# A change to a kernel

A Trainium2 kernel in raw Bass. Each change is traced through the code before it is run; then its result is given, and at the end why.

## The inputs

From the reference program:

~~~python
kernel_name = 'mk_adj_preln_d1_adj_r2_53883b'
_drawn_inputs = setup_inputs
def setup_inputs(seed: int=0):
    np.random.seed(seed)
    _w = jnp.asarray
    def _rec_inputs():
        import jax
        import jax.numpy as jnp
        _gk = jax.random.key(seed)
        x = 8.953e-05 + 1 * jax.random.normal(jax.random.fold_in(_gk, 1), (5000, 64), jnp.float32)
        _w = (1.0 + jnp.arange(5000, dtype=jnp.float32)) ** (-0.5)
        _w = _w / _w.mean()
        _pij = jnp.clip(0.0032 * _w[:, None] * _w[None, :], 0.0, 1.0)
        _a = jax.random.uniform(jax.random.fold_in(_gk, 2), (5000, 5000)) < _pij
        _a = jnp.logical_or(_a, jnp.eye(5000, dtype=bool))
        _af = _a.astype(jnp.float32)
        _af = _af * jax.random.uniform(jax.random.fold_in(_gk, 3), (5000, 5000), jnp.float32, 0.05, 1)
        adj = _af
        return (x, adj)
    x, adj = _rec_inputs()
    def _L0_gnn_setup():
        import jax, jax.numpy as jnp
        import numpy as np
        N = 5000
        F = 64
        H = 64
        EPS = 1e-07
        key = jax.random.key(seed)
        k1, k2, k3, k4, k5 = jax.random.split(key, 5)
        x = jax.random.normal(k1, (N, F), dtype=jnp.float32)
        adj_matrix = jax.random.uniform(k2, (N, N), dtype=jnp.float32)
        num_neighbors = jax.random.uniform(k3, (N,), dtype=jnp.float32)
        fc_w = jax.random.normal(k4, (H, 2 * F), dtype=jnp.float32) / np.sqrt(2 * F)
        fc_b = jax.random.normal(k5, (H,), dtype=jnp.float32) * 0.01
        return {'x': x, 'adj_matrix': adj_matrix, 'num_neighbors': num_neighbors, 'fc_w': fc_w, 'fc_b': fc_b}
    _L0_gnn_all = _L0_gnn_setup()
    _L0_gnn_in = {k: v for k, v in _L0_gnn_all.items() if k in ('num_neighbors', 'fc_w', 'fc_b')}
    del _L0_gnn_all
    return {'x': x, 'adj': adj, 'L0_gnn_num_neighbors': _L0_gnn_in['num_neighbors'], 'L0_gnn_fc_w': _L0_gnn_in['fc_w'], 'L0_gnn_fc_b': _L0_gnn_in['fc_b']}
def setup_inputs(seed=0):
    import zlib
    import numpy as np
    out = dict(_drawn_inputs(seed))
    spreads = {}
    factors = {}
    for name, (base, spread) in spreads.items():
        noise = np.random.default_rng([zlib.crc32(name.encode()), seed]).standard_normal(out[name].shape)
        drawn = base * np.exp(spread * noise) if base else spread * noise
        out[name] = jnp.asarray(drawn.astype(out[name].dtype))
    for name, factor in factors.items():
        out[name] = (out[name] * factor).astype(out[name].dtype)
    return out
~~~

## The kernel

This version passes the check below. Lines that stand in the diff are not repeated here, as marked.

~~~python
from contextlib import ExitStack
import numpy as np
import concourse.bass as bass
from concourse import mybir
# ... lines 5 to 320 stand in the diff
                dve.wait_ge(ln_dve, LN_OPS * part + 2)
                nc.vector.tensor_tensor(h_sb[:, t0:t1, :], x_sb[:, t0:t1, :], bcast(mean[:, t0:t1]),
                                        ALU.subtract).then_inc(ln_dve, 1)
# ... lines 324 to 330 stand in the diff
            def normalize(part):
                t0, t1 = PARTS[part]
# ... lines 333 to 479 stand in the diff
    x = np.ascontiguousarray(x)
    n, f = x.shape
    whole = n // P * P
    order = np.concatenate([np.arange(whole).reshape(P, whole // P).T.ravel(), np.arange(whole, n)])
    adj_t = np.asarray(adj)[order][:, order].T
    arrays = {"x": x}
    for g, (first, tiles, _) in enumerate(GROUPS):
        part = adj_t[:, first * P:(first + tiles) * P]
        arrays[f"adj_group{g}"] = np.ascontiguousarray(np.pad(part, ((0, 0), (0, -part.shape[1] % ALIGN))))
    arrays["num_neighbors"] = np.ascontiguousarray(L0_gnn_num_neighbors)
    arrays["fc_t"] = np.ascontiguousarray(np.asarray(L0_gnn_fc_w).T)
    arrays["fc_b"] = np.ascontiguousarray(L0_gnn_fc_b)
    nc = _bacc.Bacc("TRN2", target_bir_lowering=False, num_devices=1)
    ap = {k: nc.dram_tensor(k, v.shape, mybir.dt.from_np(v.dtype), kind="ExternalInput").ap() for k, v in arrays.items()}
    out = nc.dram_tensor("out", (n, f), F32, kind="ExternalOutput").ap()
    gnn_layer(nc, ap["x"], [ap[f"adj_group{g}"] for g in range(len(GROUPS))], ap["num_neighbors"], ap["fc_t"],
              ap["fc_b"], out)
    r = _run(nc, [arrays], core_ids=[0])
    return r.results[0]["out"]
~~~

## The check

Each version is built for the chip and then run in the instruction-level simulator with its race detector on. The run must end, and the outputs must be finite and agree with the reference within bounds. A version can fail by a data race, a semaphore race, a deadlock, NaN or inf, wrong values, a read of memory that it has not written, or a refusal by the build. The simulator fills memory that was never written with NaN and refuses most reads of bytes that still belong to an earlier tile.

## Change 1, to the kernel above

~~~diff
--- before.py
+++ after.py
@@ -5,316 +5,222 @@
 ALU = mybir.AluOpType
 ACT = mybir.ActivationFunctionType
 F32 = mybir.dt.float32
-F32R = mybir.dt.float32r
 AX_X = mybir.AxisListType.X
-P = 128
-BANK = 512
-BANK_TILES = BANK // P
-RAW = 7
-PLAIN = 4
-SPLITS = RAW - 1
-EXTRA = 3
-HALVES = 3
-PEEL = (10, 24, 10)
-LAST = 1
-ROUND = 8
+LANES = 128
+BLOCK = 512
+RUN = BLOCK // LANES
+HALF = 64
+SLOTS = 4
 LN_EPS = 1e-5
 DIV_EPS = 1e-7
-GROUPS = [(0, 16, 0), (16, 16, 4), (32, 8, 2)]
-ALIGN = 64
+P = 1
+GROUPS = [(0, 2048, 0), (2048, 2048, 2), (4096, 904, 4)]
+ALIGN = 1
 def gnn_layer(nc, x, adj_groups, num_neighbors, fc_t, fc_b, out):
     N, F = x.shape
-    CH = N // P
-    REM = N - CH * P
+    assert F == HALF
+    CH = N // LANES
+    REM = N - CH * LANES
     TILES = CH + 1
-    assert 0 < REM <= 32 and TILES % ROUND == 0 and all((CH - k - LAST) % RAW == 0 for k in PEEL) and 2 * F == P
+    FULL = CH // RUN
+    TAIL_RUN = CH - FULL * RUN
+    TAIL0 = FULL * BLOCK
+    REM0 = CH * LANES
+    assert 0 < REM <= 32 and TAIL_RUN == RUN - 1 and TILES % (2 * RUN) == 0
     G = len(GROUPS)
-    assert sum(g[1] for g in GROUPS) == TILES
-    WIDE = GROUPS[0][1] * P
-    ROUNDS = TILES // ROUND
-    REM_AT = 7
-    SUMS_AT = HALVES - 1
-    TRANSPOSE_AT = {1 + 3 * r: r for r in range(ROUNDS)}
-    HT_AT = {c + HALVES: r for c, r in TRANSPOSE_AT.items()}
-    SELF_AT = {c + 2: r for c, r in TRANSPOSE_AT.items()}
-    SELF_OUT_AT = {c + HALVES: r for c, r in SELF_AT.items()}
-    NEIGHBOR_AT = [{}, {5: 0, 14: 1}, {2: 2, 5: 3}]
-    FINISH_AT = [{c + HALVES: r for c, r in k.items()} for k in NEIGHBOR_AT]
-    def cols(g):
-        t0, tiles, _ = GROUPS[g]
-        return t0 * P, min(N, (t0 + tiles) * P) - t0 * P
+    BANKS = TILES // (2 * RUN)
+    LAST_W = N - (2 * BANKS - 1) * BLOCK
+    WIDE = max(g[1] for g in GROUPS)
     def banks(g):
-        w = cols(g)[1]
-        return [(GROUPS[g][2] + b, b * BANK, min(BANK, w - b * BANK)) for b in range(-(-w // BANK))]
-    def plain(n, s):
-        return s == PLAIN or (isinstance(n, int) and n < EXTRA)
-    def split_index(q, s):
-        return q * SPLITS + s - (s > PLAIN) - EXTRA
-    def half_slot(s):
-        return (s - (s > PLAIN)) % HALVES
-    def half_slot_free(n, s):
-        last = [s - d for d in range(1, RAW + 1) if (s - d) % RAW != PLAIN and half_slot((s - d) % RAW) == half_slot(s)][0]
-        return n + (last - s) + 1
+        first, w, b0 = GROUPS[g]
+        return range(b0, b0 + -(-w // (2 * BLOCK)))
+    def sides(g, b):
+        first, w, _ = GROUPS[g]
+        c = b * 2 * BLOCK - first
+        return [(0, c, min(BLOCK, w - c)), (1, c + BLOCK, min(BLOCK, w - c - BLOCK))]
+    LOADS = []
+    for g in range(G):
+        for m in range(FULL + 1):
+            n = RUN if m < FULL else TAIL_RUN
+            step = RUN if g < G - 1 else (2 if m < FULL else 1)
+            LOADS += [(g, m, i, min(n, i + step)) for i in range(0, n, step)]
+    FIRST_LOAD = [[ld[0] for ld in LOADS].index(g) for g in range(G)]
+    REM_AFTER = [4, FIRST_LOAD[1] + 1, FIRST_LOAD[2] + 1]
+    PREPARE_AFTER = {FIRST_LOAD[0] + 3 + b: b for b in range(BANKS)}
+    SELF_AFTER = {FIRST_LOAD[1] + 2 * b: b for b in range(2)}
+    SELF_AFTER |= {FIRST_LOAD[2] + 2 + 4 * b: b + 2 for b in range(3)}
+    NEIGHBOR_AFTER = {FIRST_LOAD[1] + 1 + 2 * b: b for b in range(2)}
+    NEIGHBOR_AFTER |= {FIRST_LOAD[2] + 4 + 4 * b: b + 2 for b in range(2)}
+    PARTS = [(0, 2 * RUN), (2 * RUN, TILES)]
+    LN_OPS = 9
     with ExitStack() as ctx:
         def sb(name, shape, dt=F32):
             return ctx.enter_context(nc.sbuf_tensor(name, shape, dt))
         def sem(name):
             return ctx.enter_context(nc.semaphore(name))
-        raw = [sb(f"raw{s}", [P, WIDE]) for s in range(RAW)]
-        hi = [sb(f"hi{s}", [P, WIDE], F32R) for s in range(HALVES)]
-        lo = [sb(f"lo{s}", [P, WIDE], F32R) for s in range(HALVES)]
+        raw = [sb(f"raw{s}", [LANES, RUN * WIDE]) for s in range(SLOTS)]
         adj_rem = sb("adj_rem", [REM, WIDE])
-        x_sb = sb("x_sb", [P, TILES, F])
-        h_sb = sb("h_sb", [P, TILES, F])
-        square = sb("square", [P, TILES, F])
-        self_sb = sb("self_sb", [P, TILES, F])
-        h_parts = sb("h_parts", [P, TILES, 2, F], F32R)
-        w_split = [sb(f"w_split{s}", [P, 2 * F], F32R) for s in range(RAW)]
-        w_plain = {s: sb(f"w_plain{s}", [P, 2 * F]) for s in (*range(EXTRA), PLAIN)}
-        w_rem = sb("w_rem", [REM, 2 * F])
-        ht = [sb(f"ht{i}", [F + 1, ROUND * P]) for i in range(2)]
-        sums = sb("sums", [P, WIDE])
-        prod = sb("prod", [P, ROUND * F])
-        w_self = sb("w_self", [F + 1, F])
+        x_sb = sb("x_sb", [LANES, TILES, F])
+        h_sb = sb("h_sb", [LANES, TILES, F])
+        out_sb = sb("out_sb", [LANES, TILES, F])
+        ht = sb("ht", [LANES, BANKS, BLOCK])
+        rnn_bc = sb("rnn_bc", [LANES, BANKS, BLOCK])
+        sums = [sb(f"sums{i}", [LANES, BLOCK]) for i in range(2)]
+        nn = sb("nn", [2 * BANKS, BLOCK])
+        rnn = sb("rnn", [2 * BANKS, BLOCK])
+        pick = sb("pick", [2 * BANKS, 2 * BANKS, HALF])
+        w_self = sb("w_self", [2 * F, F])
         w_nbr = sb("w_nbr", [2 * F, F])
-        nn = sb("nn", [P, TILES])
-        rnn = sb("rnn", [P, TILES])
-        ident = sb("ident", [P, P])
-        mean = sb("mean", [P, TILES])
-        var = sb("var", [P, TILES])
-        std = sb("std", [P, TILES])
-        rstd = sb("rstd", [P, TILES])
-        psum = [ctx.enter_context(nc.psum_tensor(f"bank{b}", [P, BANK], F32)) for b in range(8)]
-        T_BANKS, S_BANK = (2, 3), 0
-        PIECES = [(0, 8, 1), (8, 16, 1), (16, 24, 0), (24, 32, 1), (32, 36, 0), (36, 40, 1)]
-        END = 4
-        assert (G * CH - 1) % RAW == PLAIN
+        bias = sb("bias", [1, F])
+        bias_run = sb("bias_run", [1, RUN, F])
+        ones = sb("ones", [1, LANES])
+        ident = sb("ident", [LANES, LANES])
+        mean = sb("mean", [LANES, TILES])
+        var = sb("var", [LANES, TILES])
+        std = sb("std", [LANES, TILES])
+        rstd = sb("rstd", [LANES, TILES])
+        warm = sb("warm", [LANES, 1])
+        acc = [ctx.enter_context(nc.psum_tensor(f"acc{b}", [LANES, BLOCK], F32)) for b in range(BANKS)]
+        turned = ctx.enter_context(nc.psum_tensor("turned", [LANES, BLOCK], F32))
+        y = [ctx.enter_context(nc.psum_tensor(f"y{s}", [LANES, 2, RUN, F], F32)) for s in range(2)]
         x_cleared = sem("x_cleared")
         x_loaded = [sem("x_loaded_first"), sem("x_loaded_rest")]
         nn_cleared = sem("nn_cleared")
         nn_loaded = sem("nn_loaded")
         weights_loaded = sem("weights_loaded")
-        raw_loaded = [sem(f"raw_loaded{s}") for s in range(RAW)]
+        loaded = [sem(f"loaded{s}") for s in range(SLOTS)]
         rem_loaded = sem("rem_loaded")
         ln_dve = sem("ln_dve")
         ln_act = sem("ln_act")
         ident_cleared = sem("ident_cleared")
         ident_ready = sem("ident_ready")
-        ones_ready = sem("ones_ready")
-        h_hi_done = sem("h_hi_done")
-        h_lo_done = sem("h_lo_done")
-        plain_cleared = sem("plain_cleared")
-        rem_ready = sem("rem_ready")
-        staged = sem("staged")
-        hi_done = sem("hi_done")
-        lo_done = sem("lo_done")
-        pe_done = sem("pe_done")
-        rem_done = sem("rem_done")
-        ht_transposed = sem("ht_transposed")
-        ht_copied = sem("ht_copied")
-        self_summed = sem("self_summed")
-        self_copied = sem("self_copied")
-        sums_copied = sem("sums_copied")
-        y_ready = sem("y_ready")
-        combine = sem("combine")
-        bank_done = sem("bank_done")
-        last_sums_copied = sem("last_sums_copied")
-        rem_stored = sem("rem_stored")
+        warm_ready = sem("warm_ready")
+        pad_cleared = sem("pad_cleared")
+        small_ready = sem("small_ready")
+        rnn_chain = sem("rnn_chain")
+        load_used = sem("load_used")
+        rem_used = sem("rem_used")
+        turned_done = sem("turned_done")
+        turned_copied = sem("turned_copied")
+        spread_done = sem("spread_done")
+        spread_copied = sem("spread_copied")
+        scaled = sem("scaled")
+        y_done = sem("y_done")
         out_ready = sem("out_ready")
         stored = sem("stored")
-        rnn_chain = sem("rnn_chain")
-        table_loaded = sem("table_loaded")
-        LN_OPS = 8
-        PARTS = [(0, ROUND), (ROUND, TILES)]
-        x_main = x[0:CH * P, :].rearrange("(p t) f -> p t f", t=CH)
-        nn_main = num_neighbors[0:CH * P].rearrange("(p t) -> p t", t=CH)
-        nn_rem = num_neighbors[CH * P:N].rearrange("(p t) -> p t", t=1)
-        out_main = out[0:CH * P, :].rearrange("(p t) f -> p t f", t=CH)
-        bias_row = fc_b.rearrange("(a f) -> a f", a=1)
+        rem_stored = sem("rem_stored")
+        def h_of(t):
+            b, s, i = t // (2 * RUN), t // RUN % 2, t % RUN
+            return 2 * RUN * b + 2 * i + s
+        def runs(v, r):
+            return v.rearrange("(p i) f -> p (i f)", i=r)
         def bcast(v):
-            return v.unsqueeze(2).to_broadcast([P, v.shape[1], F])
-        def steps(eng, g, step, between=None):
-            def written_out(c):
-                n = g * CH + c
-                step(c, n, n // RAW, n % RAW)
-            for c in range(PEEL[g]):
-                written_out(c)
-                if between is not None:
-                    between(c)
-            with eng.Fori(0, (CH - PEEL[g] - LAST) // RAW) as it:
-                for j in range(RAW):
-                    c0 = PEEL[g] + j
-                    n0 = g * CH + c0
-                    step(it * RAW + c0, it * RAW + n0, it + n0 // RAW, n0 % RAW)
-            for c in range(CH - LAST, CH):
-                written_out(c)
-        def started(n, back):
-            return not isinstance(n, int) or n >= back
+            return v.unsqueeze(2).to_broadcast([LANES, v.shape[1], F])
         block = ctx.enter_context(nc.Block())
         @block.sync
         def _(sp):
-            def load(g):
-                w = cols(g)[1]
-                def step(c, n, q, s):
-                    if started(n, RAW):
-                        if not plain(n - RAW, s):
-                            sp.wait_ge(lo_done, split_index(q - 1, s) + 1)
-                        else:
-                            sp.wait_ge(pe_done, n - RAW + 1)
-                    k0 = c * P
-                    sp.dma_start(raw[s][:, 0:w], adj_groups[g][bass.ds(k0, P), 0:w]).then_inc(raw_loaded[s], 16)
-                return step
+            def load(n):
+                g, m, i0, i1 = LOADS[n]
+                w = GROUPS[g][1]
+                if n >= SLOTS:
+                    sp.wait_ge(load_used, n - SLOTS + 1)
+                r = RUN if m < FULL else TAIL_RUN
+                rows = runs(adj_groups[g][m * BLOCK:m * BLOCK + r * LANES, 0:w], r)
+                sp.dma_start(raw[n % SLOTS][:, 0:(i1 - i0) * w], rows[:, i0 * w:i1 * w]).then_inc(loaded[n % SLOTS], 16)
             def load_rem(g):
-                w = cols(g)[1]
+                w = GROUPS[g][1]
                 if g:
-                    sp.wait_ge(rem_done, g)
-                sp.dma_start(adj_rem[:, 0:w], adj_groups[g][CH * P:N, 0:w]).then_inc(rem_loaded, 16)
-            def store(t0, t1):
-                n_rows = min(t1, CH) - t0
-                sp.dma_start(out_main[:, t0:t0 + n_rows, :], self_sb[:, t0:t0 + n_rows, :]).then_inc(stored, 16)
-            sp.dma_start(x_sb[:, 0:ROUND, :], x_main[:, 0:ROUND, :]).then_inc(x_loaded[0], 16)
-            sp.dma_start(x_sb[:, ROUND:CH, :], x_main[:, ROUND:CH, :]).then_inc(x_loaded[1], 16)
+                    sp.wait_ge(rem_used, g)
+                sp.dma_start(adj_rem[:, 0:w], adj_groups[g][REM0:N, 0:w]).then_inc(rem_loaded, 16)
+            for m in range(2):
+                sp.dma_start(x_sb[:, RUN * m:RUN * (m + 1), :].rearrange("p t f -> p (t f)"),
+                             runs(x[m * BLOCK:(m + 1) * BLOCK, :], RUN)).then_inc(x_loaded[0], 16)
+            load(0)
+            sp.dma_start(x_sb[:, RUN * 2:RUN * FULL, :].rearrange("p (m i) f -> p m (i f)", i=RUN),
+                         x[2 * BLOCK:TAIL0, :].rearrange("(m p i) f -> p m (i f)", p=LANES, i=RUN)
+                         ).then_inc(x_loaded[1], 16)
+            sp.dma_start(x_sb[:, RUN * FULL:CH, :].rearrange("p t f -> p (t f)"),
+                         runs(x[TAIL0:REM0, :], TAIL_RUN)).then_inc(x_loaded[1], 16)
             sp.wait_ge(x_cleared, 1)
-            sp.dma_start(x_sb[0:REM, CH, :], x[CH * P:N, :]).then_inc(x_loaded[1], 16)
-            def between(g):
-                def other(c):
-                    if c == REM_AT - 2:
-                        load_rem(g)
-                    if g == 0 and c == RAW - 1:
-                        load_small()
-                return other
-            def load_small():
-                sp.wait_ge(table_loaded, 1)
-                sp.dma_start(nn[:, 0:CH], nn_main).then_inc(nn_loaded, 16)
-                sp.dma_start(nn[0:REM, CH:TILES], nn_rem).then_inc(nn_loaded, 16)
-                sp.dma_start(w_self[0:F, :], fc_t[0:F, :]).then_inc(weights_loaded, 16)
-                sp.dma_start(w_self[F:F + 1, :], bias_row).then_inc(weights_loaded, 16)
-                sp.dma_start(w_nbr[0:F, :], fc_t[F:2 * F, :]).then_inc(weights_loaded, 16)
-                sp.dma_start(w_nbr[F:2 * F, :], fc_t[F:2 * F, :]).then_inc(weights_loaded, 16)
-            for g in range(G):
-                steps(sp, g, load(g), between(g))
-                if g:
-                    t0, tiles, _ = GROUPS[g - 1]
-                    sp.wait_ge(out_ready, 2 * g)
-                    store(t0, t0 + tiles)
-            for k in range(END, len(PIECES)):
-                sp.wait_ge(out_ready, k + 1)
-                store(PIECES[k][0], PIECES[k][1])
-            sp.wait_ge(stored, 16 * (G - 1 + len(PIECES) - END))
+            sp.dma_start(x_sb[0:REM, CH, :], x[REM0:N, :]).then_inc(x_loaded[1], 16)
+            load(1)
+            sp.wait_ge(nn_cleared, 1)
+            sp.dma_start(nn[0:2 * BANKS - 1, :],
+                         num_neighbors[0:N - LAST_W].rearrange("(m n) -> m n", n=BLOCK)).then_inc(nn_loaded, 16)
+            sp.dma_start(nn[2 * BANKS - 1:2 * BANKS, 0:LAST_W],
+                         num_neighbors[N - LAST_W:N].rearrange("(m n) -> m n", m=1)).then_inc(nn_loaded, 16)
+            for s in range(2):
+                sp.dma_start(w_self[s * F:(s + 1) * F, :], fc_t[0:F, :]).then_inc(weights_loaded, 16)
+                sp.dma_start(w_nbr[s * F:(s + 1) * F, :], fc_t[F:2 * F, :]).then_inc(weights_loaded, 16)
+            sp.dma_start(bias[:], fc_b.rearrange("(a f) -> a f", a=1)).then_inc(weights_loaded, 16)
+            load_rem(0)
+            for n in range(2, len(LOADS)):
+                load(n)
+                if n in (FIRST_LOAD[1] - 2, FIRST_LOAD[2] - 2):
+                    load_rem(LOADS[n][0] + 1)
+            sp.wait_ge(out_ready, BANKS)
+            sp.dma_start(out[REM0:N, :], out_sb[0:REM, CH, :]).then_inc(rem_stored, 16)
+            sp.wait_ge(rem_stored, 16)
         @block.gpsimd
         def _(pool):
             nc.gpsimd.memset(ident[:], 0.0).then_inc(ident_cleared, 1)
             pool.wait_ge(ident_cleared, 1)
             nc.gpsimd.affine_select(out=ident[:], in_=ident[:], compare_op=ALU.not_equal, fill=1.0, base=0,
-                                    pattern=[[-1, P]], channel_multiplier=1).then_inc(ident_ready, 1)
-            pool.wait_ge(plain_cleared, len(w_plain) + 1)
-            pool.wait_ge(h_hi_done, 1)
-            pool.wait_ge(h_lo_done, 1)
-            def step(c, n, q, s):
-                if started(n, RAW):
-                    pool.wait_ge(pe_done, n - RAW + 1)
-                if not plain(n, s):
-                    nc.gpsimd.tensor_copy(w_split[s][:].rearrange("p (a b f) -> p a b f", a=1, b=2),
-                                          h_parts[:, bass.ds(c, 1), :, :]).then_inc(staged, 1)
-                else:
-                    nc.gpsimd.tensor_copy(w_plain[s][:, 0:F].rearrange("p (a f) -> p a f", a=1),
-                                          h_sb[:, bass.ds(c, 1), :]).then_inc(staged, 1)
-            def rest_of_h(c):
-                if c == ROUND - 1:
-                    pool.wait_ge(h_hi_done, 2)
-                    pool.wait_ge(h_lo_done, 2)
-                    nc.gpsimd.tensor_copy(w_rem[:, 0:F], h_sb[0:REM, CH, :]).then_inc(rem_ready, 1)
-            for g in range(G):
-                steps(pool, g, step, rest_of_h if g == 0 else None)
+                                    pattern=[[-1, LANES]], channel_multiplier=1).then_inc(ident_ready, 1)
         @block.scalar
         def _(act):
-            act.wait_ge(nn_cleared, 1)
-            nc.scalar.activation(std[:, 0:1], nn[:, 0:1], ACT.Sqrt).then_inc(table_loaded, 1)
-            def high(g):
-                w = cols(g)[1]
-                def step(c, n, q, s):
-                    if plain(n, s):
-                        return
-                    act.wait_ge(raw_loaded[s], 16 * q + 16)
-                    free = half_slot_free(n, s)
-                    if not isinstance(free, int) or free > 0:
-                        act.wait_ge(pe_done, free)
-                    nc.scalar.activation(hi[half_slot(s)][:, 0:w], raw[s][:, 0:w], ACT.Copy).then_inc(hi_done, 1)
-                return step
+            act.wait_ge(warm_ready, 1)
+            nc.scalar.activation(std[:, 0:1], warm[:], ACT.Sqrt)
             def ln_square(part):
                 t0, t1 = PARTS[part]
                 act.wait_ge(ln_dve, LN_OPS * part + 3)
-                nc.scalar.activation(square[:, t0:t1, :], h_sb[:, t0:t1, :], ACT.Square).then_inc(ln_act, 1)
+                nc.scalar.activation(out_sb[:, t0:t1, :], h_sb[:, t0:t1, :], ACT.Square).then_inc(ln_act, 1)
             def ln_std(part):
                 t0, t1 = PARTS[part]
                 act.wait_ge(ln_dve, LN_OPS * part + 5)
                 nc.scalar.activation(std[:, t0:t1], var[:, t0:t1], ACT.Sqrt).then_inc(ln_act, 1)
-            def split_h(part):
-                t0, t1 = PARTS[part]
-                act.wait_ge(ln_dve, LN_OPS * (part + 1))
-                nc.scalar.activation(h_parts[:, t0:t1, 0, :], h_sb[:, t0:t1, :], ACT.Copy).then_inc(h_hi_done, 1)
-            def copy_ht(r):
-                for i, b in enumerate(T_BANKS):
-                    act.wait_ge(ht_transposed, 2 * r + i + 1)
-                    if r >= 2 and i == 0:
-                        act.wait_ge(self_summed, r - 1)
-                    nc.scalar.activation(ht[r % 2][0:F, i * BANK:(i + 1) * BANK], psum[b][0:F, :],
-                                         ACT.Copy).then_inc(ht_copied, 1)
-            def copy_sums(g):
-                if g:
-                    act.wait_ge(y_ready, 2 * g)
+            def copy_turned(b):
+                act.wait_ge(turned_done, b + 1)
+                nc.scalar.activation(ht[:, b, :], turned[:], ACT.Copy).then_inc(turned_copied, 1)
+            def copy_spread(b):
+                act.wait_ge(spread_done, b + 1)
+                nc.scalar.activation(rnn_bc[:, b, :], y[b % 2][:].rearrange("p h i f -> p (h i f)"),
+                                     ACT.Copy).then_inc(spread_copied, 1)
+            def store(g):
+                t0 = banks(g)[0] * 2 * RUN
+                act.wait_ge(out_ready, banks(g)[-1] + 1)
                 if g < G - 1:
-                    act.wait_ge(pe_done, CH * (g + 1))
+                    t1 = (banks(g)[-1] + 1) * 2 * RUN
+                    act.dma_start(out[t0 * LANES:t1 * LANES, :].rearrange("(m p i) f -> p m (i f)", p=LANES, i=RUN),
+                                  out_sb[:, t0:t1, :].rearrange("p (m i) f -> p m (i f)", i=RUN)).then_inc(stored, 16)
                 else:
-                    act.wait_ge(bank_done, 1)
-                for b, c0, w in banks(g)[:1 if g == G - 1 else None]:
-                    nc.scalar.activation(sums[:, c0:c0 + w], psum[b][:, 0:w], ACT.Copy).then_inc(sums_copied, 1)
-            ln_square(0)
-            ln_std(0)
-            split_h(0)
-            ln_square(1)
+                    t1 = RUN * FULL
+                    act.dma_start(runs(out[t0 * LANES:t1 * LANES, :], RUN),
+                                  out_sb[:, t0:t1, :].rearrange("p t f -> p (t f)")).then_inc(stored, 16)
+                    act.dma_start(runs(out[TAIL0:REM0, :], TAIL_RUN),
+                                  out_sb[:, t1:CH, :].rearrange("p t f -> p (t f)")).then_inc(stored, 16)
+            for part in range(2):
+                ln_square(part)
+                ln_std(part)
+            for b in range(BANKS):
+                copy_turned(b)
+                copy_spread(b)
             for g in range(G):
-                def between(c, g=g):
-                    if g == 0 and c in (3, 5):
-                        (ln_std, split_h)[c // 5](1)
-                    if g and c == SUMS_AT:
-                        copy_sums(g - 1)
-                    if g == 1 and c in HT_AT:
-                        copy_ht(HT_AT[c])
-                steps(act, g, high(g), between)
-            copy_sums(G - 1)
-            act.wait_ge(out_ready, len(PIECES))
-            act.dma_start(out[CH * P:N, :], self_sb[0:REM, CH, :]).then_inc(rem_stored, 16)
-            act.wait_ge(rem_stored, 16)
+                store(g)
+            act.wait_ge(stored, 16 * (G + 1))
         @block.vector
         def _(dve):
+            nc.vector.memset(warm[:], 1.0).then_inc(warm_ready, 1)
             nc.vector.memset(x_sb[:, CH, :], 0.0).then_inc(x_cleared, 1)
             nc.vector.memset(nn[:], 1.0).then_inc(nn_cleared, 1)
-            for i in range(2):
-                nc.vector.memset(ht[i][F:F + 1, :], 1.0).then_inc(ones_ready, 1)
-            for w in (*w_plain.values(), w_rem):
-                nc.vector.memset(w[:], 0.0).then_inc(plain_cleared, 1)
-            def low(g):
-                w = cols(g)[1]
-                def step(c, n, q, s):
-                    if plain(n, s):
-                        return
-                    dve.wait_ge(hi_done, split_index(q, s) + 1)
-                    i = half_slot(s)
-                    nc.vector.tensor_tensor(lo[i][:, 0:w], raw[s][:, 0:w], hi[i][:, 0:w].bitcast(F32),
-                                            ALU.subtract).then_inc(lo_done, 1)
-                return step
-            def invert_neighbors():
-                dve.wait_ge(nn_loaded, 32)
-                nc.vector.tensor_scalar(nn[:], nn[:], DIV_EPS, None, ALU.add).then_inc(rnn_chain, 1)
-                dve.wait_ge(rnn_chain, 1)
-                nc.vector.reciprocal(rnn[:], nn[:]).then_inc(rnn_chain, 1)
+            nc.vector.memset(ones[:], 1.0).then_inc(small_ready, 1)
+            nc.vector.memset(acc[BANKS - 1][HALF:LANES, LAST_W:BLOCK], 0.0).then_inc(pad_cleared, 1)
             def center(part):
                 t0, t1 = PARTS[part]
                 if part:
-                    dve.wait_ge(x_loaded[1], 32)
+                    dve.wait_ge(x_loaded[1], 48)
                 else:
-                    dve.wait_ge(x_loaded[0], 16)
+                    dve.wait_ge(x_loaded[0], 32)
                 nc.vector.tensor_reduce(mean[:, t0:t1], x_sb[:, t0:t1, :], AX_X, ALU.add).then_inc(ln_dve, 1)
                 dve.wait_ge(ln_dve, LN_OPS * part + 1)
                 nc.vector.tensor_scalar(mean[:, t0:t1], mean[:, t0:t1], 1.0 / F, None, ALU.mult).then_inc(ln_dve, 1)
@@ -324,7 +230,7 @@
             def variance(part):
                 t0, t1 = PARTS[part]
                 dve.wait_ge(ln_act, 2 * part + 1)
-                nc.vector.tensor_reduce(var[:, t0:t1], square[:, t0:t1, :], AX_X, ALU.add).then_inc(ln_dve, 1)
+                nc.vector.tensor_reduce(var[:, t0:t1], out_sb[:, t0:t1, :], AX_X, ALU.add).then_inc(ln_dve, 1)
                 dve.wait_ge(ln_dve, LN_OPS * part + 4)
                 nc.vector.tensor_scalar(var[:, t0:t1], var[:, t0:t1], 1.0 / F, LN_EPS, ALU.mult,
                                         ALU.add).then_inc(ln_dve, 1)
@@ -333,147 +239,140 @@
                 dve.wait_ge(ln_act, 2 * part + 2)
                 nc.vector.reciprocal(rstd[:, t0:t1], std[:, t0:t1]).then_inc(ln_dve, 1)
                 dve.wait_ge(ln_dve, LN_OPS * part + 6)
-                nc.vector.tensor_tensor(h_sb[:, t0:t1, :], h_sb[:, t0:t1, :], bcast(rstd[:, t0:t1]),
+                nc.vector.tensor_tensor(out_sb[:, t0:t1, :], h_sb[:, t0:t1, :], bcast(rstd[:, t0:t1]),
                                         ALU.mult).then_inc(ln_dve, 1)
                 dve.wait_ge(ln_dve, LN_OPS * part + 7)
-                nc.vector.tensor_scalar(h_sb[:, t0:t1, :], h_sb[:, t0:t1, :], 0.0, None, ALU.max).then_inc(ln_dve, 1)
-            def low_h(part):
-                t0, t1 = PARTS[part]
-                dve.wait_ge(h_hi_done, part + 1)
-                nc.vector.tensor_tensor(h_parts[:, t0:t1, 1, :], h_sb[:, t0:t1, :],
-                                        h_parts[:, t0:t1, 0, :].bitcast(F32), ALU.subtract).then_inc(h_lo_done, 1)
-            def copy_self(r):
-                dve.wait_ge(self_summed, r + 1)
-                nc.vector.tensor_copy(self_sb[:, r * ROUND:(r + 1) * ROUND, :],
-                                      psum[S_BANK][:].rearrange("p (t f) -> p t f", f=F)).then_inc(self_copied, 1)
-            def finish(k):
-                t0, t1, b = PIECES[k]
-                t = slice(t0, t1)
-                p3 = prod[:, 0:(t1 - t0) * F].rearrange("p (t f) -> p t f", f=F)
-                dve.wait_ge(y_ready, k + 1)
-                if k == 0:
-                    dve.wait_ge(rnn_chain, 2)
-                nc.vector.tensor_tensor(p3, psum[b][:, 0:(t1 - t0) * F].rearrange("p (t f) -> p t f", f=F),
-                                        bcast(rnn[:, t]), ALU.mult).then_inc(combine, 1)
-                dve.wait_ge(combine, 2 * k + 1)
-                dve.wait_ge(self_copied, -(-t1 // ROUND))
-                nc.vector.tensor_tensor(self_sb[:, t, :], p3, self_sb[:, t, :], ALU.add).then_inc(combine, 1)
-                dve.wait_ge(combine, 2 * k + 2)
-                nc.vector.scalar_tensor_tensor(self_sb[:, t, :], self_sb[:, t, :], 0.0, x_sb[:, t, :],
-                                               ALU.max, ALU.add).then_inc(out_ready, 1)
-            def copy_last_sums():
-                b, c0, w = banks(G - 1)[1]
-                dve.wait_ge(y_ready, END)
-                dve.wait_ge(bank_done, 2)
-                nc.vector.tensor_copy(sums[:, c0:c0 + w], psum[b][:, 0:w]).then_inc(last_sums_copied, 1)
-            center(0)
-            variance(0)
-            normalize(0)
-            low_h(0)
-            center(1)
-            variance(1)
+                from_ = out_sb[:, t0:t1, :].rearrange("p (b s i) f -> p s b i f", s=2, i=RUN)
+                to = h_sb[:, t0:t1, :].rearrange("p (b i s) f -> p s b i f", s=2, i=RUN)
+                for s in range(2):
+                    nc.vector.tensor_scalar(to[:, s, :, :, :], from_[:, s, :, :, :], 0.0, None,
+                                            ALU.max).then_inc(ln_dve, 1)
+            def invert_neighbors():
+                dve.wait_ge(nn_loaded, 32)
+                nc.vector.tensor_scalar(nn[:], nn[:], DIV_EPS, None, ALU.add).then_inc(rnn_chain, 1)
+                dve.wait_ge(rnn_chain, 1)
+                nc.vector.reciprocal(rnn[:], nn[:]).then_inc(rnn_chain, 1)
+            def spread_weights():
+                dve.wait_ge(ident_ready, 1)
+                k = 2 * BANKS
+                nc.vector.tensor_copy(pick[:], ident[0:k, 0:k].unsqueeze(2).to_broadcast([k, k, HALF])
+                                      ).then_inc(small_ready, 1)
+                dve.wait_ge(weights_loaded, 80)
+                nc.vector.tensor_copy(bias_run[:], bias[:].unsqueeze(1).to_broadcast([1, RUN, F])
+                                      ).then_inc(small_ready, 1)
+            def scale(g, b):
+                dve.wait_ge(load_used, (FIRST_LOAD + [len(LOADS)])[g + 1])
+                dve.wait_ge(spread_copied, b + 1)
+                if b >= 2:
+                    dve.wait_ge(y_done, b - 1)
+                nc.vector.tensor_tensor(sums[b % 2][:], acc[b][:], rnn_bc[:, b, :], ALU.mult).then_inc(scaled, 1)
+            def finish(b):
+                dve.wait_ge(y_done, b + 1)
+                for s in range(2):
+                    t0 = 2 * RUN * b + RUN * s
+                    last = nc.vector.scalar_tensor_tensor(out_sb[:, t0:t0 + RUN, :], y[s][:, b % 2, :, :], 0.0,
+                                                          x_sb[:, t0:t0 + RUN, :], ALU.max, ALU.add)
+                last.then_inc(out_ready, 1)
+            for part in range(2):
+                center(part)
+                variance(part)
+                normalize(part)
+            invert_neighbors()
+            spread_weights()
             for g in range(G):
-                def between(c, g=g):
-                    if g == 0 and c in (3, 5):
-                        (normalize, low_h)[c // 5](1)
-                    if g == 0 and c == PEEL[g] - 1:
-                        invert_neighbors()
-                    if g == 1 and c in SELF_OUT_AT:
-                        copy_self(SELF_OUT_AT[c])
-                    if c in FINISH_AT[g]:
-                        finish(FINISH_AT[g][c])
-                steps(dve, g, low(g), between)
-            copy_last_sums()
-            for k in range(END, len(PIECES)):
-                finish(k)
+                for b in banks(g):
+                    scale(g, b)
+                for b in banks(g):
+                    finish(b)
         @block.tensor
         def _(pe):
-            def transpose_h(r):
-                if r:
-                    pe.wait_ge(ht_copied, 2 * r)
+            def multiply(n):
+                g, m, i0, i1 = LOADS[n]
+                w = GROUPS[g][1]
+                pe.wait_ge(loaded[n % SLOTS], 16 * (n // SLOTS) + 16)
+                for i in range(i0, i1):
+                    t = m * RUN + i
+                    c = (i - i0) * w
+                    for b in banks(g):
+                        for s, c0, width in sides(g, b):
+                            last = nc.tensor.matmul(acc[b][s * HALF:(s + 1) * HALF, 0:width], h_sb[:, h_of(t), :],
+                                                    raw[n % SLOTS][:, c + c0:c + c0 + width],
+                                                    start=t == 0, stop=t == CH - 1,
+                                                    tile_position=(0, s * HALF))
+                last.then_inc(load_used, 1)
+            def remainder(g):
+                pe.wait_ge(rem_loaded, 16 * (g + 1))
+                for b in banks(g):
+                    for s, c0, width in sides(g, b):
+                        last = nc.tensor.matmul(acc[b][s * HALF:(s + 1) * HALF, 0:width], h_sb[0:REM, h_of(CH), :],
+                                                adj_rem[:, c0:c0 + width], start=False, stop=False,
+                                                tile_position=(0, s * HALF))
+                last.then_inc(rem_used, 1)
+            def turn(b):
+                if b:
+                    pe.wait_ge(turned_copied, b)
+                for i in range(RUN):
+                    t = 2 * (RUN * b + i)
+                    last = nc.tensor.transpose(turned[:, i * LANES:(i + 1) * LANES],
+                                               h_sb[:, t:t + 2, :].rearrange("p s f -> p (s f)"), ident[:])
+                last.then_inc(turned_done, 1)
+            def spread(b):
+                if b >= 2:
+                    pe.wait_ge(spread_copied, b - 1)
+                for s in range(2):
+                    m = 2 * b + s
+                    last = nc.tensor.matmul(y[b % 2][s * HALF:(s + 1) * HALF].rearrange("p h i f -> p (h i f)"),
+                                            pick[:, m, :], rnn[:], start=True, stop=True,
+                                            tile_position=(0, s * HALF))
+                last.then_inc(spread_done, 1)
+            def self_part(b):
+                if b >= 2:
+                    pe.wait_ge(out_ready, b - 1)
                 else:
-                    pe.wait_ge(sums_copied, len(banks(0)))
-                for i in range(ROUND):
-                    t = r * ROUND + i
-                    b = T_BANKS[i // BANK_TILES]
-                    last = nc.tensor.transpose(psum[b][0:F, (i % BANK_TILES) * P:(i % BANK_TILES + 1) * P],
-                                               h_sb[:, t, :], ident[:])
-                    if i % BANK_TILES == BANK_TILES - 1:
-                        last.then_inc(ht_transposed, 1)
-            def self_part(r):
-                pe.wait_ge(ht_copied, 2 * (r + 1))
-                if r:
-                    pe.wait_ge(self_copied, r)
-                for i in range(ROUND):
-                    last = nc.tensor.matmul(psum[S_BANK][:, i * F:(i + 1) * F],
-                                            ht[r % 2][:, i * P:(i + 1) * P], w_self[:], start=True, stop=True)
-                last.then_inc(self_summed, 1)
-            def neighbor_part(k):
-                t0, t1, b = PIECES[k]
-                g = [t0 >= first for first, _, _ in GROUPS].count(True) - 1
-                i0 = t0 - GROUPS[g][0]
-                if k == len(PIECES) - 1:
-                    pe.wait_ge(last_sums_copied, 1)
-                else:
-                    before = sum(len(banks(j)) for j in range(g))
-                    pe.wait_ge(sums_copied, before + (i0 + t1 - t0) // BANK_TILES)
-                users = [j for j in range(k) if PIECES[j][2] == b]
-                if users:
-                    pe.wait_ge(combine, 2 * users[-1] + 1)
-                for i in range(t1 - t0):
-                    last = nc.tensor.matmul(psum[b][:, i * F:(i + 1) * F],
-                                            sums[:, (i0 + i) * P:(i0 + i + 1) * P], w_nbr[:], start=True, stop=True)
-                last.then_inc(y_ready, 1)
-            def remainder(g):
-                pe.wait_ge(rem_ready, 1)
-                pe.wait_ge(rem_loaded, 16 * (g + 1))
-                for b, c0, w in banks(g):
-                    last = nc.tensor.matmul(psum[b][:, 0:w], w_rem[:], adj_rem[:, c0:c0 + w], start=False, stop=False)
-                last.then_inc(rem_done, 1)
-            def multiply(g):
-                def step(c, n, q, s):
-                    first = isinstance(c, int) and c == 0
-                    end = isinstance(c, int) and c == CH - 1
-                    pe.wait_ge(staged, n + 1)
-                    if not plain(n, s):
-                        i = half_slot(s)
-                        pe.wait_ge(hi_done, split_index(q, s) + 1)
-                        for b, c0, w in banks(g):
-                            nc.tensor.matmul(psum[b][:, 0:w], w_split[s][:], hi[i][:, c0:c0 + w],
-                                             start=first, stop=False)
-                        pe.wait_ge(lo_done, split_index(q, s) + 1)
-                        for b, c0, w in banks(g):
-                            last = nc.tensor.matmul(psum[b][:, 0:w], w_split[s][:], lo[i][:, c0:c0 + w],
-                                                    start=False, stop=end)
-                    else:
-                        pe.wait_ge(raw_loaded[s], 16 * q + 16)
-                        for b, c0, w in banks(g):
-                            last = nc.tensor.matmul(psum[b][:, 0:w], w_plain[s][:], raw[s][:, c0:c0 + w],
-                                                    start=first, stop=end)
-                            if end and g == G - 1:
-                                last.then_inc(bank_done, 1)
-                    if not (end and g == G - 1):
-                        last.then_inc(pe_done, 1)
-                return step
-            for g in range(G):
-                if g == 2:
-                    pe.wait_ge(ht_copied, 2 * (TILES // ROUND))
-                def between(c, g=g):
-                    if c == REM_AT:
-                        remainder(g)
-                    if g == 1 and c in SELF_AT:
-                        self_part(SELF_AT[c])
-                    if g == 1 and c in TRANSPOSE_AT:
-                        transpose_h(TRANSPOSE_AT[c])
-                    if c in NEIGHBOR_AT[g]:
-                        neighbor_part(NEIGHBOR_AT[g][c])
-                steps(pe, g, multiply(g), between)
-                if g == 0:
-                    pe.wait_ge(ident_ready, 1)
-                    pe.wait_ge(ones_ready, 2)
-                    pe.wait_ge(weights_loaded, 64)
-            for k in range(END, len(PIECES)):
-                neighbor_part(k)
+                    pe.wait_ge(spread_copied, BANKS)
+                for s in range(2):
+                    nc.tensor.matmul(y[s][:, b % 2, :, :], ones[:], bias_run[:], start=True, stop=False)
+                for i in range(RUN):
+                    for s in range(2):
+                        k = slice(s * HALF, (s + 1) * HALF)
+                        nc.tensor.matmul(y[s][:, b % 2, i, :], ht[k, b, i * LANES:(i + 1) * LANES], w_self[k, :],
+                                         start=False, stop=False)
+            def lanes(m, i):
+                if m < FULL:
+                    return slice(i, BLOCK, RUN)
+                return slice(i, TAIL_RUN * LANES, TAIL_RUN) if i < TAIL_RUN else slice(TAIL_RUN * LANES, BLOCK)
+            def neighbor_part(b):
+                pe.wait_ge(scaled, b + 1)
+                for i in range(RUN):
+                    for s in range(2):
+                        k = slice(s * HALF, (s + 1) * HALF)
+                        last = nc.tensor.matmul(y[s][:, b % 2, i, :], sums[b % 2][k, lanes(2 * b + s, i)], w_nbr[k, :],
+                                                start=False, stop=i == RUN - 1)
+                last.then_inc(y_done, 1)
+            pe.wait_ge(pad_cleared, 1)
+            pe.wait_ge(ident_ready, 1)
+            pe.wait_ge(ln_dve, LN_OPS)
+            for n in range(len(LOADS)):
+                if n == 2:
+                    pe.wait_ge(ln_dve, 2 * LN_OPS)
+                multiply(n)
+                if n in REM_AFTER:
+                    remainder(REM_AFTER.index(n))
+                if n in PREPARE_AFTER:
+                    b = PREPARE_AFTER[n]
+                    if b == 0:
+                        pe.wait_ge(rnn_chain, 2)
+                        pe.wait_ge(small_ready, 3)
+                        pe.wait_ge(weights_loaded, 80)
+                    turn(b)
+                    spread(b)
+                if n in SELF_AFTER:
+                    b = SELF_AFTER[n]
+                    pe.wait_ge(turned_copied, b + 1)
+                    self_part(b)
+                if n in NEIGHBOR_AFTER:
+                    neighbor_part(NEIGHBOR_AFTER[n])
+            neighbor_part(BANKS - 1)
 def kernel(x, adj, L0_gnn_num_neighbors, L0_gnn_fc_w, L0_gnn_fc_b):
     import concourse.bacc as _bacc
     from concourse.bass_utils import run_bass_kernel_spmd as _run
~~~

### Trace

1. Hunks in order.
 - Constants: float32r splitting goes; `LANES=128`, `BLOCK=512`, `RUN=4`, `SLOTS=4`. `P=1`, `ALIGN=1` and `GROUPS` now count columns.
 - Schedule tables: `LOADS`, `REM_AFTER`, `PREPARE_AFTER`, `SELF_AFTER`, `NEIGHBOR_AFTER`.
 - Buffers: four `raw` slots, `ht`, `rnn_bc`, `sums`, `pick`; PSUM `acc` x5, `turned`, `y` x2. New semaphores.
 - SP: run-wise loads, with slots returned by `load_used`. Pool: only the identity. ACT: layer-norm, PSUM copies, stores.
 - DVE: `LN_OPS` 9, permuted ReLU, `scale`, `finish`.
 - PE: 64-column tiles, transposes, spreading, accumulation in `y`.

2. Sizes. CH=39, REM=8, TILES=40, FULL=9, TAIL_RUN=3, TAIL0=4608, REM0=4992, BANKS=5, LAST_W=392. SBUF bytes per partition: raw 131072, adj_rem 8192, x/h/out 30720, ht and rnn_bc 20480, sums 4096, nn and rnn 4096, pick 2560, the rest about 3500. The total is near 204700, against about 212992 usable. PSUM is 5+1+2 = 8 banks, exactly full. Both fit.

3. Host layout with `P = 1`. `whole = n`, so `order` is `arange(5000)` plus an empty tail. Groups are 2048, 2048 and 904 columns of `adj.T`, and padding is zero. `rows` takes the full width, so `(i f)` is contiguous. Partition p of load m then holds source rows 512m+4p+i, the rows that `x_sb[:, 4m+i]` holds. The tail uses 4608+3p+i on both sides.

4. Load tables. Groups 0 and 1 have 10 loads each; group 2 has 18+3=21; 41 in all. FIRST_LOAD=[0,10,20], REM_AFTER=[4,11,21]. PREPARE is 3..7, SELF is 10,12,22,26,30, NEIGHBOR is 11,13,24,28, and the last comes after the loop. `loaded[n % SLOTS]` is awaited at 16*(n//4)+16. Load n goes out only after `load_used` reaches n-3, so each slot semaphore has one DMA in flight. The last, n=40, uses slot 0 and awaits 176 = 11 loads (0,4,...,40). Exact.

5. `adj_rem`: load_rem(1) follows load 8 and awaits `rem_used` 1, given after load 4. load_rem(2) follows load 18 and awaits 2, given after load 11. The reads await 16, 32 and 48. Is there a cycle? SP at load 18 needs `load_used` 15, which PE reaches without rem 2. None.

6. Layer norm. `x_loaded[0]` gets two DMAs, awaited at 32; `x_loaded[1]` gets three, awaited at 48. DVE increments: three in `center`, two in `variance`, four in `normalize`, which is 9. ACT awaits 3 and 5, then 12 and 14. `out_sb` holds the squares, then the normalized values after the variance read has finished (waits +4 and +6). `h_sb` is overwritten after +7. Tile 39's lanes 8..127 were zeroed, so eps keeps them finite.

7. Permutation. The ReLU sends tile 8b+4s+i to slot 8b+2i+s, and `h_of` gives the same. Tile 39 maps to 32+6+1=39. PE starts after `ln_dve` 9 for loads 0 and 1 (tiles 0..7) and awaits 18 before load 2. Remainder use comes after load 4. Nothing is read early.

8. Accumulation in `acc`. Side s writes partitions 64s..64s+63. `start=t == 0` clears only that side's quadrants; the Trainium skill's PSUM page gives the zero region as bank by quadrants written, so the two sides do not erase each other. Remainders come with start=False after tile 0. The unwritten columns 392..511 of side 1 in acc[4] are zeroed by the memset under `pad_cleared`, which PE awaits; a start clears bits, not data. `scale` therefore reads finite values there.

9. Reciprocals. `nn` is filled with 1.0, then nine rows and a 392-wide row arrive (32). `pick[:, m, :]` selects row m, so `spread` puts rnn row 2b+s on the right half. `small_ready` has three increments (ones, pick, bias_run); `weights_loaded` has five DMAs, 80. `y[b % 2]` is reused at b=2 after `spread_copied` 1; self_part(0) awaits all 5. `turned` is reused only after `turned_copied` b.

10. Output algebra. The transpose of slots 8b+2i and +1 puts s on the partition half, so `ht[k, b, ...]` gives tile 8b+4s+i. `lanes` gives columns i,i+4,... for full runs, i,i+3,... below 384 for m=9, and 384..511 for the remainder tile: 128 columns each. Rows match `finish`, which adds x after max with 0. The bias enters once through K=1. Scaling before the linear map equals scaling after it.

11. `y` flags. The bias matmul's start clears bits of the whole bank, both `b % 2` halves. Is another block's sum open then? PE order is self 0, neighbor 0, self 1, neighbor 1, and so on, so every earlier group has ended.

12. Can PE write a `y` bank while DVE reads it? self_part(1) writes half 1 after load 12, while finish(0) reads half 0 after `y_done` 1. self_part(1) awaits `spread_copied` only; for b>=2, `out_ready` b-1 covers finish(b-2), not finish(b-1). The bytes differ, but bank and quadrants are shared, and no semaphore orders the pair. The same skill page warns that simultaneous access there raises a collision. In time, finish(0) is two 256-column DVE ops, already released while PE runs 16 fp32 512-column matmuls of load 12. Later pairs have loads 14..22, 25..26 and 29..30 between them. Overlap looks absent on the expected schedule. This remains the main exposure.

13. Row tiles. The s=0 and s=1 K=64 products go to separate banks `y[0]` and `y[1]`. The K=1 bias product at row 0 and the row-64 products share `y[1]`; another matmul, row 0 into `y[0]`, stands between. The skill does not say whether different tile sizes collide here. Row position is not passed for these products; it must match the start partitions of their operands.

14. Waits and stores. neighbor_part(2) needs scaled 3, which follows finish(1) and load_used 20; self 4 needs out_ready 3, given after load 24's neighbor part; the last needs load_used 41. No cycle appears. `sums` is reused after `y_done` b-1. ACT issues four stores, 64 = 16*(G+1), and SP stores the remainder rows after out_ready 5. All 5000 rows are covered.

15. Weighing. Addresses, counts, flags and algebra agree throughout. The riskiest access is self_part(b+1) beside finish(b) in one bank: disjoint bytes, separated by at least the matmuls of `multiply(n)`, though not by a semaphore. A bank-level ordering check would call it a race; an address-level or time-based one would not. A pass is the likelier forecast.

Verdict before the run: it passes the check (chance of passing: 70 in 100).

### Result

The version failed with a data race.

~~~text
PsumBankConflict: PSUM bank conflict (core 0): PE WRITE(y0) and the earlier DVE READ(y0) both use PSUM bank 6, partitions 0-31, and nothing orders them: the earlier instruction is DVE instruction #30 and engine PE is only synchronized with DVE instructions through #28.
Prior Instruction I-255 : DVE TensorScalarPtr wait:S[y_done]>=1 out=[dt.float32@out_sb_set:[[2560, 128], [1, 256]]] in=[dt.float32@y0_set:[[512, 128], [1, 256]], 0, dt.float32@x_sb_set:[[2560, 128], [1, 256]]] op0=AluOpType.max reverse0=False op1=AluOpType.add reverse1=False apply_transpose=False is_tensor_scalar_addr=False is_scalar_tensor_tensor=True is_tensor_tensor_scan=False negate_second_output=False 
Current Instruction I-577 :  PE Matmult wait:S[spread_copied]>=5 out=[dt.float32@y0_set+256:[[512, 128], [1, 256]]] in=[dt.float32@bias_run_set:[[256, 1], [1, 256]], dt.float32@ones_set:[[128, 1], [1, 128]]] start_tensor_calc=True stop_tensor_calc=False tile_size=(32, 128) tile_position=(0, 0) 
~~~

## Trying a fix

Step 12 found this: the refused pair is `self_part(1)`'s bias write at `y0+256` and `finish(0)`'s read, DVE #30, in bank 6. PE's `scaled` wait covers only #28. `self_part(b)` must await `finish(b-1)`, hence `out_ready` at `b`, from `b=1` on.

~~~diff
--- before.py
+++ after.py
@@ -327,6 +327,6 @@
                 last.then_inc(spread_done, 1)
             def self_part(b):
-                if b >= 2:
-                    pe.wait_ge(out_ready, b - 1)
+                if b:
+                    pe.wait_ge(out_ready, b)
                 else:
                     pe.wait_ge(spread_copied, BANKS)
~~~

With `out_ready` at `b`, both reads of `finish(b-1)` precede every write of block `b`; DVE is FIFO, so the second read's increment covers the first. `finish(b-1)` needs `y_done` `b`, issued earlier by PE, and its scales need only loads already consumed, so no cycle appears. `self_part(0)` still awaits all five spreads. Remaining risk: a later fault this one hid, such as the mixed row tiles in `y[1]`; block 0 already got past those. Chance of passing: 88 in 100.

The patched version passed the check.

The run confirms the wait: `self_part` at block 1 no longer draws the conflict, nor do the later blocks, though the patched version was not run on a chip. It cures the fault. Since `out_ready` follows the second read, the `y[0]` write also waits for the read of `y[1]`, which the bank rule does not ask. It gives up the overlap of one block's self part with the preceding `finish`.

## Why change 1 failed

PSUM is guarded by bank and quadrant, so two column halves of one bank are not two buffers. The message reports the pair by bank and partitions, and the Trainium skill's PSUM page agrees: disjoint columns collide too, if the accesses overlap in time. Here overlap looks unlikely (not run). Before the change, `self_part` awaited `self_copied` at `r`, and `neighbor_part` awaited `combine` for the bank's previous user.

The trace in hindsight. Step 12 found this exact pair and wrote "no semaphore orders the pair". It then set it aside because "Overlap looks absent on the expected schedule". Step 15 left open, without support, that the race check might go by bytes or by simulated time. The stated check includes a race detector and counts a data race as a failure, and the skill page's rule is to guard by bank and quadrant, not by address.

Step 13 understated the page: its quotation says, without limiting tile size, that different row tiles cannot access one bank at the same time. The bias matmul, printed for `y[0]` as `tile_size=(32, 128) tile_position=(0, 0)`, and the row-64 products still share `y[1]` in the patched version. The simulator's pass leaves the chip's behaviour there unsettled.

To carry over. When two engines access one PSUM bank in the same 32-partition quadrant, as where its column halves serve as a double buffer between TensorE and VectorE, have semaphores order every such pair of accesses. Disjoint columns or a comfortable time gap do not order the pair.
